# Relational graph layer with linear attention and quantised gated feed-forward network

A Trainium2 kernel in raw Bass, and a series of changes to it. Each change is traced through the code, then its result is given.

The kernel normalises 1250 node rows in ten tiles of 125, and Scalar and Vector write each tile, scaled, as a high and a low float16 half into `xgst`, from which sync stores it to `xg` in DRAM. Pool then gathers rows of `xg` by edge source into `ring`, Vector builds one-hot matrices of the destinations, and Tensor multiplies the two to sum neighbours per group of 32 nodes and relation. The same tile loop projects q, k, v and the self term, forms the softmaxed linear-attention context, and applies `relW` to the sums of the tile before. Weight passes W1, W2, WP, GU and WD follow, with operands split into high and low float32r parts. Every engine runs its own queue, ordered by counted semaphores, and SBUF stacks that are closed and reopened let later tensors reuse earlier bytes.

## The inputs

The reference program's inputs, by name, type and shape:

~~~text
x: float32 [1250, 512]
src: int32 [40000]
dst: int32 [40000]
edge_type_4: int32 [40000]
L0_gnn_self_W: float32 [512, 512]
L0_gnn_self_b: float32 [512]
L0_gnn_rel_W: float32 [4, 512, 512]
L0_gnn_rel_b: float32 [4, 512]
L0_gnn_ln1_w: float32 [512]
L0_gnn_ln1_b: float32 [512]
L0_gnn_W1: float32 [512, 1024]
L0_gnn_b1: float32 [1024]
L0_gnn_W2: float32 [1024, 512]
L0_gnn_b2: float32 [512]
L0_gnn_ln2_w: float32 [512]
L0_gnn_ln2_b: float32 [512]
L0_mix_Wq: float32 [512, 512]
L0_mix_bq: float32 [512]
L0_mix_Wk: float32 [512, 512]
L0_mix_bk: float32 [512]
L0_mix_Wv: float32 [512, 512]
L0_mix_bv: float32 [512]
L0_mix_Wp: float32 [512, 512]
L0_mix_bp: float32 [512]
L0_ffn_w_gate: float32 [1408, 512]
L0_ffn_w_up: float32 [1408, 512]
L0_ffn_w_down: float32 [512, 1408]
~~~

## The kernel

This version passes the check below. Parts that the changes do not touch are left out, as marked.

~~~python
from contextlib import ExitStack
import numpy as np
import concourse.bass as bass
from concourse import mybir
F32, F32R, F16, I32 = mybir.dt.float32, mybir.dt.float32r, mybir.dt.float16, mybir.dt.int32
ALU, ACT, AX = mybir.AluOpType, mybir.ActivationFunctionType, mybir.AxisListType
EPS = 1e-5
N, D, E, R, HEADS = 1250, 512, 40000, 4, 8
P = 128
T, NT = 10, 125
C = D // P
DH = D // HEADS
FF1, FFN = 2 * D, 1408
K1, KF = FF1 // P, FFN // P
GROUPS_PER_TILE, GW = 4, 32
G = T * GROUPS_PER_TILE
ETILES = (E + P - 1) // P
EB = (ETILES + P - 1) // P
ROUND, HALF = 10, 5
KEY = 2048
NO_DST = 4095.0
XSCALE = 1024.0
CH = [(0, 418), (418, 834), (834, 1250)]
CHW = 418
def program(nc, a, out):
    x, src, dst, typ = a["x"], a["src"], a["dst"], a["edge_type_4"]
    xg = nc.dram_tensor("xn_parts", (N, 2 * D), F16).ap()
    top = ExitStack()
    with top:
        def sem(name):
            return top.enter_context(nc.semaphore(name))
        def tensors(stack):
            return lambda name, shape, dt=F32: stack.enter_context(nc.sbuf_tensor(name, shape, dt))
        bank = [top.enter_context(nc.psum_tensor(f"bank{i}", [P, 512], F32)) for i in range(8)]
        sb = tensors(top)
        ident = sb("ident", [P, P])
        epsc = sb("epsc", [P, 1])
        bmask = sb("bmask", [P, P])
        st = ExitStack()
        sb = tensors(st)
        ctxbd = sb("ctxbd", [P, 4, P])
        ksumbd = sb("ksumbd", [P, 4, P])
        st.close()
        sb = tensors(top)
        wrawP = [sb(f"wrawP{s}", [P, C * P]) for s in range(2)]
        pair = sb("pair", [P, 2, P])
        b1c = sb("b1c", [P, K1])
        lnst = sb("lnst", [NT, T, 6])
        lnst4 = sb("lnst4", [NT, T, C, 6])
        lnmv = sb("lnmv", [NT, T, 2])
        lnsd = sb("lnsd", [NT, T])
        lnrs = sb("lnrs", [NT, T])
        st = ExitStack()
        sb = tensors(st)
        wrawA = [sb(f"wrawA{s}", [P, K1 * P]) for s in range(2)]
        tmpA = [sb(f"tmpA{s}", [P, CHW]) for s in range(2)]
        at = sb("at", [P, CHW])
        b2 = sb("b2", [NT, D])
        st.close()
        sb = tensors(top)
        yx = sb("yx", [NT, T, D])
        qs = sb("qs", [P, 5, KF])
        low = ExitStack()
        sb = tensors(low)
        xn = sb("xn", [NT, T, D])
        qT = sb("qT", [P, C, N])
        st = ExitStack()
        sb = tensors(st)
        wstage = sb("wstage", [P, 3, C, D])
        xgst = sb("xgst", [NT, 2, 2 * D], F16)
        ei = sb("ei", [P, 3, EB, P], I32)
        ekey = sb("ekey", [P, EB, P])
        esrc = sb("esrc", [P, EB, P])
        edst = sb("edst", [P, EB, P])
        emin = sb("emin", [P, EB])
        emax = sb("emax", [P, EB])
        gbi = sb("gbi", [P, G + 1], I32)
        tni = sb("tni", [P, EB], I32)
        tn = sb("tn", [P, EB])
        tnr = sb("tnr", [P, EB])
        ga = sb("ga", [P, G + 1])
        gv = sb("gv", [P, EB, 2, G + 1])
        gm = sb("gm", [2 * (G + 1), 1])
        gr = sb("gr", [1, 2 * (G + 1)])
        ikey = sb("ikey", [P, P], I32)
        st.close()
        st = ExitStack()
        sb = tensors(st)
        ST = sb("ST", [P, C, R, P])
        S_sb = sb("S_sb", [P, 2, D])
# ... lines 91 to 93 left out
        kf = sb("kf", [NT, D])
        relW = sb("relW", [P, R * C, D])
        vf = sb("vf", [NT, 4, 130])
        wqkv = sb("wqkv", [P, C, 3, D])
        selfW = sb("selfW", [P, C, D])
        ring = sb("ring", [P, ROUND, 2 * D], F16)
        bcast = {n: sb("b_" + n, [NT, D]) for n in ("bq", "bk", "bv", "self_b", "ln1_w", "ln1_b")}
        relb = sb("relb", [P, D])
        xs = sb("xs", [NT, D])
        xT = sb("xT", [P, C, NT])
        oh = sb("oh", [P, 2, HALF, P], F16)
        keyT = sb("keyT", [P, EB * P])
        srcT = sb("srcT", [P, EB * P], I32)
        idx = sb("idx", [P, 2, HALF], I32)
        gb = sb("gb", [P, G + 1])
# ... lines 109 to 115 left out
        A = sb("A", [P, 4, GW])
        zero16 = sb("zero16", [P, D], F16)
        one16 = sb("one16", [P, 2], F16)
        ones = sb("ones", [P, 2])
        mxq = sb("mxq", [NT, HEADS])
# ... lines 121 to 127 left out
        rs = sb("rs", [NT, 1])
        st.close()
        st = ExitStack()
        sb = tensors(st)
        x1h = sb("x1h", [P, C, N], F32R)
        x1l = sb("x1l", [P, C, N], F32R)
        up = ExitStack()
        sb = tensors(up)
        gh = sb("gh", [P, K1, N], F32R)
        gl = sb("gl", [P, K1, N], F32R)
        whA = [sb(f"whA{s}", [P, K1 * P], F32R) for s in range(2)]
        wlA = [sb(f"wlA{s}", [P, K1 * P], F32R) for s in range(2)]
        outTA = sb("outTA", [P, N])
        up.close()
        sb = tensors(st)
        bcast2 = {n: sb("c_" + n, [NT, D]) for n in ("ln2_w", "ln2_b", "bp")}
        st.close()
        low.close()
        st = ExitStack()
        sb = tensors(st)
        hh = sb("hh", [P, KF, N], F32R)
        hl = sb("hl", [P, KF, N], F32R)
        up = ExitStack()
        sb = tensors(up)
        wrawF = [sb(f"wrawF{s}", [P, C * P]) for s in range(2)]
        wqF = [sb(f"wqF{s}", [P, C * P]) for s in range(2)]
# ... lines 154 to 170 left out
        N_CONSTS = 9
        QSTEPS = 8
        N_BOUND = 5 + 4 * EB
        s = {}
        def S(name):
            if name not in s:
                s[name] = sem(name)
            return s[name]
        xg_stored = [S("xg_stored0"), S("xg_stored1")]
        gathered = [S(f"gathered{k}") for k in range(ROUND)]
        PER_TILE = dict(
            xs_ready=1, xnT_ps=1, xT_ready=1, q_ps=1, k_ps=1, v_ps=1, self_ps=1,
            q_biased=1, k_biased=1, v_biased=1, self_added=1, q_shift=1, k_shift=1, q_exp=1, k_exp=1,
            q_soft=1, k_soft=1, qT_ps=1, qT_saved=1, ctx_done=1,
            group_done=4, S_saved=8, ST_ps=4, ST_saved=4, cnt_ready=1, A_ready=1, rel_done=1, y_ready=1,
            var_ready=1, sd_ready=1, x1_ready=1, soft_step=6, tail_step=7)
        def cur(name, i, k=1):
            return PER_TILE[name] * (i + 1) + k
        def prev(name, i):
            return PER_TILE[name] * (i + 1)
        def start_credit(eng, names):
            for n in names:
                eng.sem_inc(S(n), PER_TILE[n])
        def transposes(dst_bank, src_of, n, rows, cols, width):
            for c in range(n):
                last = nc.tensor.transpose(dst_bank[0:cols, c * width:c * width + rows], src_of(c), ident[0:rows, 0:rows])
            return last
        def bview(b, n, w):
            return b[:, 0:n * w].rearrange("p (c w) -> p c w", c=n)
        TS, QK, SPS, AGG, CTX = bank[1], (bank[2], bank[3]), bank[4], bank[5], (bank[6], bank[7])
        TP = bank[0]
        SUMT = (TS, bank[3], TS, TS)
        CNT = bank[0][:, 504:505]
        DEG = bank[0][0:NT, 506:508]
        MARK = bank[0][:, 508:509]
        CREDIT = 4
        PASS_COUNTS = dict(loaded=0) | {k: CREDIT for k in ("whi", "wlo", "mm", "wT", "quant", "outT", "backT", "backed", "used")}
# ... lines 208 to 223 left out
            def s(self, what, slot):
                return S(f"{self.name}_loaded{slot}" if what == "loaded" else f"pass_{what}{slot}")
            def cur(self, what, u, k=None):
                m = self.per[what]
                return u * m + (self.base[what] + (m if k is None else k))
            def prev(self, what, u):
                return u * self.per[what] + self.base[what]
# ... lines 231 to 237 left out
        WP = Pass("wp", 2, C, wp_src, wrawP, whA, wlA, (x1h, x1l), "mix", outT=outTA)
        GU = Pass("gu", KF, C, gu_src, wrawF, whF, wlF, (nh, nl), "gateup", q=wqF)
        WD = Pass("wd", 2, KF, wd_src, wrawD, whD, wlD, (hh, hl), "down", q=wqD, outT=outTD)
        TB = (bank[6], bank[7])
        XB = bank[3:6]
        MB = ((bank[0], bank[1], bank[2]), (bank[3], bank[4], bank[5]))
        PLO_W1 = 2 + 3 * 2 * W1.U
        ATTN_AT = [(0, 1), (1, 0), (1, 2)]
        def quant_at(p, u, sl, k):
            tiles_before = 2 * (p.base["quant"] - CREDIT)
            return u * (2 * QSTEPS) + ((tiles_before + sl + 1) * QSTEPS + k)
        def f32(v):
            return v.bitcast(F32)
        def pass_credit(eng, whats):
            for w in whats:
                for sl in range(2):
                    eng.sem_inc(S(f"pass_{w}{sl}"), CREDIT)
        CHAIN = [(p, u, sl) for p in (W2, WP) for u in range(p.U) for sl in range(2)]
        DOWN = [(WD, u, sl) for u in range(WD.U) for sl in range(2)]
        BACK = [(0, 4), (4, 8), (8, 10)]
        def tb_of(p, sl, ci):
            return (sl * len(p.chunks) + ci) % 2
        block = top.enter_context(nc.Block())
        @block.sync
        def _(sp):
            xv = x.rearrange("(t p) f -> p t f", p=NT)
            sp.dma_start(xn[0:112, :, :], xv[0:112, :, :]).then_inc(S("x_loaded"), 16)
            sp.dma_start(xn[112:NT, :, :], xv[112:NT, :, :]).then_inc(S("x_loaded"), 16)
            sp.wait_ge(S("epad"), 1)
            full = (EB - 1) * P
            rest = E // P - full
            for n, v in enumerate((src, dst, typ)):
                sp.dma_start(ei[:, n, 0:EB - 1, :], v[0:full * P].rearrange("(b t e) -> t b e", t=P, e=P)).then_inc(S("edges_loaded"), 16)
                sp.dma_start(ei[0:rest, n, EB - 1, :], v[full * P:(full + rest) * P].rearrange("(t e) -> t e", e=P)).then_inc(S("edges_loaded"), 16)
                sp.dma_start(ei[rest:rest + 1, n, EB - 1, 0:E % P], v[(full + rest) * P:E].rearrange("(t e) -> t e", t=1)).then_inc(S("edges_loaded"), 16)
            for n, m in enumerate(("q", "k", "v")):
                sp.dma_start(wstage[:, n, :, :], a["L0_mix_W" + m].rearrange("(b p) f -> p b f", p=P)).then_inc(S(f"w{m}_loaded"), 16)
            for t in range(T):
                sp.wait_ge(S("xlo_ready"), t + 1)
                sp.wait_ge(S("xhi_ready"), t + 1)
                sp.dma_start(xg[t * NT:(t + 1) * NT, :], xgst[:, t % 2, :]).then_inc(xg_stored[t % 2], 16)
            for n, v in (("bq", "L0_mix_bq"), ("bk", "L0_mix_bk"), ("bv", "L0_mix_bv"),
                         ("self_b", "L0_gnn_self_b"), ("ln1_w", "L0_gnn_ln1_w"), ("ln1_b", "L0_gnn_ln1_b")):
                sp.dma_start(bcast[n][:, :], a[v].rearrange("(o f) -> o f", o=1).broadcast_to([NT, D])).then_inc(S("biases_loaded"), 16)
            for r in range(R):
                sp.dma_start(relb[r * GW:(r + 1) * GW, :], a["L0_gnn_rel_b"][r:r + 1, :].broadcast_to([GW, D])).then_inc(S("biases_loaded"), 16)
            sp.dma_start(selfW[:, :, :], a["L0_gnn_self_W"].rearrange("(c p) f -> p c f", p=P)).then_inc(S("selfW_loaded"), 16)
            sp.dma_start(b1c[:, :], a["L0_gnn_b1"].rearrange("(c p) -> p c", p=P), allow_slow_non_contiguous=True).then_inc(S("biases_loaded"), 16)
            sp.wait_ge(S("wT_ps"), 3 * C)
            sp.wait_ge(S("bound_int"), 1)
            sp.wait_ge(S("edge_out"), 2)
            sp.wait_ge(S("consts_vec"), N_CONSTS)
            for k in range(2):
                sp.wait_ge(xg_stored[k], 16 * T // 2)
            sp.dma_start(relW[:, :, :], a["L0_gnn_rel_W"].rearrange("r (c p) f -> p (r c) f", p=P)).then_inc(S("relW_loaded"), 16)
            def load(p, u, sl):
                sp.wait_ge(p.s(p.raw_free, sl), p.prev(p.raw_free, u))
                dst_ap = p.raw[sl][:, 0:p.K * P]
                if not p.transposed:
                    dst_ap = dst_ap.rearrange("p (k f) -> p k f", k=p.K)
                sp.dma_start(dst_ap, p.src(u, sl)).then_inc(p.s("loaded", sl), 16)
            def load_pass(p):
                with sp.Fori(0, p.U) as u:
                    for sl in range(2):
                        load(p, u, sl)
            def row(v):
                return a[v].rearrange("(o f) -> o f", o=1).broadcast_to([NT, D])
# ... lines 305 to 310 left out
            for sl in range(2):
                sp.wait_ge(W2.s("wlo", sl), W2.cur("wlo", W2.U - 1))
            sp.dma_start(yx[0:112, :, :], xv[0:112, :, :]).then_inc(S("x_again"), 16)
            sp.dma_start(yx[112:NT, :, :], xv[112:NT, :, :]).then_inc(S("x_again"), 16)
            for sl in range(2):
                sp.wait_ge(W2.s("mm", sl), W2.cur("mm", W2.U - 1))
# ... lines 317 to 335 left out
        def _(pool):
            pool.sem_inc(S("plo"), 2)
            pass_credit(pool, ["quant"])
            nc.gpsimd.memset(ident[:, :], 0.0).then_inc(S("consts_mem"), 1)
            nc.gpsimd.memset(bmask[:, :], 0.0).then_inc(S("consts_mem"), 1)
            pool.wait_ge(S("consts_mem"), 2)
            nc.gpsimd.affine_select(out=ident[:, :], in_=ident[:, :], compare_op=ALU.not_equal, fill=1.0, base=0,
                                    pattern=[[-1, P]], channel_multiplier=1).then_inc(S("consts_iota"), 1)
            nc.gpsimd.iota(gbi[:, 0:G], pattern=[[NT, T], [GW, 4]], base=0, channel_multiplier=0).then_inc(S("consts_iota"), 1)
            nc.gpsimd.memset(gbi[:, G:G + 1], N).then_inc(S("consts_iota"), 1)
            nc.gpsimd.iota(tni[:, :], pattern=[[P, EB]], base=0, channel_multiplier=1).then_inc(S("consts_iota"), 1)
            nc.gpsimd.iota(ikey[:, :], pattern=[[KEY, R], [1, GW]], base=0, channel_multiplier=0).then_inc(S("consts_iota"), 1)
            nc.gpsimd.iota(gmi[:, :, :], pattern=[[-1, 4], [0, GW]], base=0, channel_multiplier=1).then_inc(S("consts_iota"), 1)
            pool.wait_ge(S("bound_int"), 1)
            pool.wait_ge(S("edge_out"), 2)
            for k in range(2):
                pool.wait_ge(xg_stored[k], 16 * T // 2)
            n = pool.alloc_register("gather_round")
            pool.reg_mov(n, 0)
            with pool.Fori(0, G) as g:
                lo = pool.value_load(bounds[0:1, bass.ds(g, 1)], min_val=0, max_val=ETILES)
                hi = pool.value_load(bounds[0:1, bass.ds(g + (G + 1), 1)], min_val=0, max_val=ETILES)
                with pool.Fori(lo, hi, ROUND) as tb:
                    m = pool.snap(n, min_val=0, max_val=G * 33)
                    for h in range(2):
                        pool.wait_ge(S("slots_used"), m * ROUND + HALF * (h + 1))
                        nc.gpsimd.tensor_copy(idx[:, h, :], srcT[:, bass.ds(tb + HALF * h, HALF)]).then_inc(S("idx_ready"), 1)
                        pool.wait_ge(S("idx_ready"), m * 2 + (h + 1))
                        pool.sem_inc(S("pool_passed"), 1)
                        for k in range(HALF):
                            slot = HALF * h + k
                            nc.gpsimd.indirect_dma_start(
                                out=ring[:, slot, :], out_offset=None, in_=xg[:, :],
                                in_offset=bass.IndirectOffsetOnAxis(ap=idx[:, h, k:k + 1], axis=0)).then_inc(gathered[slot], 16)
                    pool.reg_add(n, n, 1)
            G_ = nc.gpsimd
            with pool.Fori(0, W1.U) as u:
                for sl in range(2):
                    for ch, (n0, n1) in enumerate(CH):
                        g = (bass.ds(2 * u + sl, 1), slice(n0, n1))
                        pool.wait_ge(S("phi"), 6 * u + (3 * sl + ch + 1))
                        G_.tensor_tensor(gl[:, g[0], g[1]].rearrange("p o n -> p (o n)"), tmpA[(3 * sl + ch) % 2][:, 0:n1 - n0],
                                         f32(gh[:, g[0], g[1]]).rearrange("p o n -> p (o n)"), ALU.subtract).then_inc(S("plo"), 1)
            pool.wait_ge(S("b2_loaded"), 16)
            pool.wait_ge(S("x1c_ps"), T)
            for t in range(T):
                G_.tensor_tensor(xn[:, t, :], xn[:, t, :], b2[:, :], ALU.add).then_inc(S("b2_added"), 1)
            for pr in range(C):
                pool.wait_ge(S("attn_hi"), pr + 1)
                G_.tensor_tensor(x1l[:, pr, :], qT[:, pr, :], f32(x1h[:, pr, :]), ALU.subtract).then_inc(S("attn_lo"), 1)
            pool.wait_ge(S("bias2_loaded"), 48)
            G_.tensor_tensor(bcast2["bp"][:, :], bcast2["bp"][:, :], bcast2["ln2_b"][:, :], ALU.add).then_inc(S("bias_sum"), 1)
            pool.wait_ge(S("bias_sum"), 1)
            def quantised(p, u, sl):
                pool.wait_ge(S("quant_step"), quant_at(p, u, sl, QSTEPS))
                w, wq = p.raw[sl][:, 0:p.K * P], p.q[sl][:, 0:p.K * P]
                G_.tensor_tensor(wq, wq, w, ALU.add).then_inc(p.s("quant", sl), 1)
            for t in range(T):
                pool.wait_ge(S("ln2_scaled"), t + 1)
                G_.tensor_tensor(xn[:, t, :], xn[:, t, :], bcast2["bp"][:, :], ALU.add).then_inc(S("ln2_ready"), 1)
            quantised(GU, 0, 0)
            quantised(GU, 0, 1)
            def gateup(u, last):
# ... lines 399 to 403 left out
                for ch, (n0, n1) in enumerate(CH):
                    pool.wait_ge(S("sil"), 3 * u + (ch + 1))
                    G_.tensor_tensor(hl[:, bass.ds(u, 1), n0:n1].rearrange("p o n -> p (o n)"), sg[ch][:, 0:n1 - n0],
                                     f32(hh[:, bass.ds(u, 1), n0:n1]).rearrange("p o n -> p (o n)"), ALU.subtract).then_inc(S("plo"), 1)
            with pool.Fori(0, GU.U - 1) as u:
                gateup(u, False)
            gateup(GU.U - 1, True)
# ... lines 411 to 415 left out
        def _(act):
            start_credit(act, ["xs_ready", "xT_ready", "q_exp", "k_exp", "qT_saved", "S_saved", "ST_saved", "sd_ready"])
            pass_credit(act, ["whi", "outT", "used"])
            act.wait_ge(S("ln0_stats"), T + 1)
            nc.scalar.activation(lnsd[:, :], lnmv[:, :, 1], ACT.Sqrt, bias=epsc[0:NT, 0:1]).then_inc(S("ln0_sd"), 1)
            def save_w(n, c):
                act.wait_ge(S("wT_ps"), n * C + c + 1)
                nc.scalar.copy(wqkv[:, c, n, :], bank[(n * C + c) % 4][:, :]).then_inc(S("wT_saved"), 1)
            for n in range(2):
                for c in range(C):
                    save_w(n, c)
            for t in range(T):
                act.wait_ge(S("xn_rows"), t + 1)
                if t >= 2:
                    act.wait_ge(xg_stored[t % 2], 16 * (t // 2))
                nc.scalar.activation(xgst[:, t % 2, 0:D], xn[:, t, :], ACT.Identity, scale=XSCALE).then_inc(S("xhi_ready"), 1)
            for c in range(C):
                save_w(2, c)
            def copy_rows(t):
                nc.scalar.copy(xs[:, :], xn[:, bass.ds(t, 1), :].rearrange("p o f -> p (o f)")).then_inc(S("xs_ready"), 1)
            def tail_sd(i):
                act.wait_ge(S("var_ready"), cur("var_ready", i))
                nc.scalar.activation(sd[:, :], mv[:, 1:2], ACT.Sqrt, bias=epsc[0:NT, 0:1]).then_inc(S("sd_ready"), 1)
            def tile(i, first):
                def save_S(j):
                    act.wait_ge(S("group_done"), cur("group_done", i, j + 1))
                    if j == 0:
                        act.wait_ge(S("cnt_ready"), prev("cnt_ready", i))
                    nc.scalar.copy(cntb[:, j:j + 1], CNT).then_inc(S("S_saved"), 1)
                    nc.scalar.activation(S_sb[:, j % 2, :], SPS[:, :], ACT.Copy, scale=1.0 / XSCALE).then_inc(S("S_saved"), 1)
                def save_ST(j):
                    act.wait_ge(S("ST_ps"), cur("ST_ps", i, j + 1))
                    nc.scalar.copy(ST[:, :, :, GW * j:GW * (j + 1)],
                                   SUMT[j][:, :].rearrange("p (c t d) -> p c t d", c=C, t=R)).then_inc(S("ST_saved"), 1)
                save_S(0)
                save_S(1)
                act.wait_ge(S("xnT_ps"), cur("xnT_ps", i))
                act.wait_ge(S("self_ps"), prev("self_ps", i))
                nc.scalar.copy(xT[:, :, :], bview(TP, C, NT)).then_inc(S("xT_ready"), 1)
                if not first:
                    act.wait_ge(S("rel_done"), cur("rel_done", i - 1))
                save_ST(0)
                save_ST(1)
                if not first:
                    tail_sd(i - 1)
                save_S(2)
                act.wait_ge(S("q_shift"), cur("q_shift", i))
                nc.scalar.activation(qf[:, :], qf[:, :], ACT.Exp).then_inc(S("q_exp"), 1)
                act.wait_ge(S("k_shift"), cur("k_shift", i))
                nc.scalar.activation(kf[:, :], kf[:, :], ACT.Exp).then_inc(S("k_exp"), 1)
                save_ST(2)
                save_S(3)
                act.wait_ge(S("qT_ps"), cur("qT_ps", i))
                nc.scalar.copy(qT[:, :, bass.ds(i * NT, NT)], bview(TP, C, NT)).then_inc(S("qT_saved"), 1)
                save_ST(3)
# ... lines 471 to 518 left out
            def no_work(p, u, sl):
                pass
# ... lines 521 to 538 left out
            def pair_operands(u):
                act.wait_ge(S("attn_ps"), 3 * u + 3)
                nc.scalar.copy(pair[:, 0, :], ksumbd[:, bass.ds(u, 1), :].rearrange("p o f -> p (o f)"))
                nc.scalar.copy(pair[:, 1, :], ctxbd[:, bass.ds(u, 1), :].rearrange("p o f -> p (o f)")).then_inc(S("pair_ready"), 1)
# ... lines 543 to 554 left out
            def beside_chain(p, u, sl):
                if p is WP and (u, sl) == (0, 0):
                    act.wait_ge(S("ln2_rs"), 1)
                    for t in range(T):
                        nc.scalar.activation(xn[:, t, :], xn[:, t, :], ACT.Copy, scale=lnrs[:, t:t + 1]).then_inc(S("ln2_scaled"), 1)
            pair_operands(0)
            weights_hi(W1, 0, 0)
# ... lines 562 to 575 left out
        def _(pe):
# ... lines 577 to 591 left out
            transposes(bank[4], lambda b: ekey[:, b, :], EB, P, P, P)
            transposes(bank[5], lambda b: esrc[:, b, :], EB, P, P, P).then_inc(S("edge_T"), 1)
            pe.wait_ge(S("bound_val"), N_BOUND)
            W2G = 2 * (G + 1)
            transposes(bank[6], lambda b: gv[:, b, :, :].rearrange("p a g -> p (a g)"), EB, P, W2G, P).then_inc(S("bound_T"), 1)
            pe.wait_ge(S("bound_max"), 1)
            nc.tensor.transpose(bank[7][0:1, 0:W2G], gm[:, 0:1], ident[0:W2G, 0:W2G]).then_inc(S("bound_T"), 1)
# ... lines 599 to 607 left out
            def relations(i, r0, r1):
                for r in range(r0, r1):
                    for c in range(C):
                        nc.tensor.matmul(AGG[0:NT, :], ST[:, c, r, 0:NT], relW[:, r * C + c, :], start=r + c == 0, stop=False)
            def relation_biases(i):
                pe.wait_ge(S("A_ready"), cur("A_ready", i))
                av = A[:, :, :].rearrange("p g d -> p (g d)")[:, 0:NT]
                nc.tensor.matmul(AGG[0:NT, :], av, relb[:, :], start=False, stop=True)
                nc.tensor.matmul(DEG, av, ones[:, :], start=True, stop=True, skip_group_check=True).then_inc(S("rel_done"), 1)
            def tile(i, first):
                def neighbours(j):
# ... lines 619 to 641 left out
                    nc.tensor.matmul(MARK, zero16[:, 0:P], zero16[:, 0:1], start=False, stop=True,
                                     skip_group_check=True).then_inc(S("group_done"), 1)
                def sums_T(j):
                    pe.wait_ge(S("S_saved"), 2 * (i * 4 + j) + 10)
                    transposes(SUMT[j], lambda c: S_sb[:, j % 2, c * P:(c + 1) * P], C, P, P, P).then_inc(S("ST_ps"), 1)
                def project(b, w, name):
                    for c in range(C):
                        last = nc.tensor.matmul(b[0:NT, :], xT[:, c, :], w(c), start=c == 0, stop=c == C - 1)
                    last.then_inc(S(name), 1)
# ... lines 651 to 678 left out
                pe.wait_ge(S("k_biased"), cur("k_biased", i))
                project(QK[1], lambda c: selfW[:, c, :], "self_ps")
                pe.wait_ge(S("k_soft"), cur("k_soft", i))
                pe.wait_ge(S("v_biased"), cur("v_biased", i))
                for pr in range(4):
                    last = nc.tensor.matmul(CTX[pr // 2][:, 130 * (pr % 2):130 * (pr % 2) + 130], kf[:, pr * P:(pr + 1) * P], vf[:, pr, :],
                                            start=False, stop=True, skip_group_check=True)
                last.then_inc(S("ctx_done"), 1)
                pe.wait_ge(S("ST_saved"), cur("ST_saved", i, 3))
                sums_T(3)
            pe.wait_ge(S("selfW_loaded"), 16)
            tile(0, True)
            pe.wait_ge(S("relW_loaded"), 16)
            pe.wait_ge(S("biases_loaded"), 16 * 11)
            with pe.Fori(1, T) as i:
                pe.wait_ge(S("ST_saved"), prev("ST_saved", i))
                tile(i, False)
            pe.wait_ge(S("ST_saved"), cur("ST_saved", T - 1, 4))
            relations(T - 1, 0, R)
            relation_biases(T - 1)
            def to_columns(name, ready, ch):
                t0 = 0 if ch == 0 else -(-CH[ch - 1][1] // NT)
                t1_ = -(-CH[ch][1] // NT)
                for t in range(t0, t1_):
                    ready(t)
                    if t >= 3:
                        pe.wait_ge(S(name + "_hi"), t - 2)
                        pe.wait_ge(S(name + "_lo"), t - 2)
                    transposes(XB[t % 3], lambda c: xn[:, t, c * P:(c + 1) * P], C, NT, P, NT).then_inc(S(name + "_ps"), 1)
                for part in ("_hi", "_lo"):
                    pe.wait_ge(S(name + part), t1_)
# ... lines 710 to 739 left out
            def nothing(*_):
                pass
            def products(p, u, sl, before=nothing, amid=nothing, after=nothing):
                for ch, (n0, n1) in enumerate(CH):
# ... lines 744 to 751 left out
                    for kc in range(p.K):
                        ws = slice(kc * P, (kc + 1) * P)
                        for wgt, mov in ((p.h, p.act[0]), (p.h, p.act[1]), (p.l, p.act[0])):
                            last = nc.tensor.matmul(MB[sl][ch][:, 0:w], wgt[sl][:, ws], mov[:, kc, n0:n1],
# ... lines 756 to 782 left out
                def weights_at(*tile_):
                    return dict(after=lambda ch: weights_T2(*tile_, 0) if ch == 1 else None,
                                amid=lambda ch: weights_T2(*tile_, 1) if ch == 2 else None)
                def body(u, last, before=nothing):
                    products(p, u, 0, before, **weights_at(p, u, 1))
                    products(p, u, 1, **weights_at(*(following if last else (p, u + 1, 0))))
# ... lines 789 to 809 left out
            def before_w1(ch):
                to_columns("x1c", x1_tile_ready, ch)
                if ch == 1:
                    pe.wait_ge(S("ctx_bd_ready"), 1)
            def x1_tile_ready(t):
                pe.wait_ge(S("x1_ready"), cur("x1_ready", t))
                if t == 2:
                    pe.wait_ge(S("y_ready"), cur("y_ready", T - 1))
            def before_w2(ch):
                pe.wait_ge(S("phi"), 3 * 2 * W1.U - 2 + ch)
                pe.wait_ge(S("plo"), PLO_W1 - 2 + ch)
            def before_wp(ch):
                if ch == 0:
                    pe.wait_ge(S("attn_hi"), C)
                    pe.wait_ge(S("attn_lo"), C)
            def before_gu(ch):
                to_columns("n3c", lambda t: pe.wait_ge(S("n3_rows"), t + 1), ch)
            def before_wd(ch):
                missing = 2 if ch == 0 else 0
                pe.wait_ge(S("sil"), 3 * GU.U - missing)
                pe.wait_ge(S("plo"), PLO_W1 + 3 * GU.U - missing)
# ... lines 831 to 838 left out
        def _(dve):
            V = nc.vector
# ... lines 841 to 847 left out
            V.memset(epsc[:, :], EPS)
            V.memset(ei[:, 0, EB - 1, :], 0)
            V.memset(ei[:, 2, EB - 1, :], 0)
            V.memset(ei[:, 1, EB - 1, :], int(NO_DST)).then_inc(S("epad"), 1)
            def const(ins):
                ins.then_inc(S("consts_vec"), 1)
# ... lines 854 to 858 left out
            const(V.tensor_copy(gb[:, :], gbi[:, :]))
            const(V.tensor_copy(iotaK[:, :], ikey[:, :]))
            const(V.tensor_copy(gmask[:, :, :], gmi[:, :, :]))
            dve.wait_ge(S("consts_vec"), 7)
            for q in range(4):
                quad = gmask[GW * q:GW * (q + 1), :, :]
                last = V.tensor_scalar(quad, quad, float(GW * q), None, ALU.is_equal)
            const(last)
            dve.wait_ge(S("consts_mem"), 2)
            V.memset(bmask[0:DH, 0:DH], 1.0)
            const(V.memset(bmask[DH:P, DH:P], 1.0))
            V.memset(vf[:, :, P:130], 1.0)
            dve.wait_ge(S("x_loaded"), 32)
            for t in range(T):
                V.bn_stats(lnst[:, t, :], xn[:, t, :]).then_inc(S("ln0_stats"), 1)
            dve.wait_ge(S("ln0_stats"), T)
            for t in range(T):
                last = V.bn_aggr(lnmv[:, t, :], lnst[:, t, :])
            last.then_inc(S("ln0_stats"), 1)
            dve.wait_ge(S("edges_loaded"), 16 * 9)
            V.scalar_tensor_tensor(ekey[:, :, :], ei[:, 2, :, :], float(KEY), ei[:, 1, :, :], ALU.mult, ALU.add).then_inc(S("edge_prep"), 1)
            V.tensor_copy(esrc[:, :, :], ei[:, 0, :, :]).then_inc(S("edge_prep"), 1)
            bv = [0]
            def bound(ins, wait=True):
                bv[0] += 1
                ins.then_inc(S("bound_val"), 1)
                if wait:
                    dve.wait_ge(S("bound_val"), bv[0])
# ... lines 887 to 890 left out
            bound(V.tensor_scalar(tnr[:, :], tn[:, :], -1.0, 400.0, ALU.mult, ALU.add))
            for b in range(EB):
                bound(V.tensor_scalar(ga[:, :], gb[:, :], emin[:, b:b + 1], None, ALU.is_ge))
                bound(V.scalar_tensor_tensor(ga[:, :], gb[:, :], emax[:, b:b + 1], ga[:, :], ALU.is_le, ALU.mult))
# ... lines 895 to 900 left out
            for t in range(T):
                V.tensor_scalar(xn[:, t, :], xn[:, t, :], lnmv[:, t, 0:1], lnrs[:, t:t + 1], ALU.subtract, ALU.mult).then_inc(S("xn_rows"), 1)
            dve.wait_ge(S("edge_T"), 1)
            V.tensor_copy(keyT[:, :], bank[4][:, 0:EB * P]).then_inc(S("edge_out"), 1)
            V.tensor_copy(srcT[:, :], bank[5][:, 0:EB * P]).then_inc(S("edge_out"), 1)
            dve.wait_ge(S("bound_T"), 1)
            V.reduce_max(gm[:, :], bank[6][0:2 * (G + 1), 0:EB * P], AX.X).then_inc(S("bound_max"), 1)
            dve.wait_ge(S("bound_T"), 2)
            V.tensor_scalar(gr[:, :], bank[7][0:1, 0:2 * (G + 1)], -1.0, 400.0, ALU.mult, ALU.add).then_inc(S("bound_row"), 1)
            dve.wait_ge(S("bound_row"), 1)
            V.tensor_scalar(bounds[:, 0:G + 1], gr[:, 0:G + 1], float(ETILES - 1), None, ALU.min)
            V.tensor_copy(bounds[:, G + 1:], bank[7][0:1, G + 1:2 * (G + 1)]).then_inc(S("bound_int"), 1)
            for t in range(T):
                dve.wait_ge(S("xhi_ready"), t + 1)
                V.scalar_tensor_tensor(xgst[:, t % 2, D:2 * D], xn[:, t, :], XSCALE, xgst[:, t % 2, 0:D],
                                       ALU.mult, ALU.subtract).then_inc(S("xlo_ready"), 1)
            n = dve.alloc_register("onehot_round")
            dve.reg_mov(n, 0)
            def onehots(g):
                lo = dve.value_load(bounds[0:1, bass.ds(g, 1)], min_val=0, max_val=ETILES)
                hi = dve.value_load(bounds[0:1, bass.ds(g + (G + 1), 1)], min_val=0, max_val=ETILES)
                m = dve.snap(n, min_val=0, max_val=G * 33)
                dve.wait_ge(S("oh_ready"), m * 2 + 2)
                V.tensor_scalar(iotaG[:, :], iotaK[:, :], gb[:, bass.ds(g, 1)], None, ALU.add).then_inc(S("iotaG_ready"), 1)
                with dve.Fori(lo, hi, ROUND) as tb:
                    m = dve.snap(n, min_val=0, max_val=G * 33)
                    for h in range(2):
                        dve.wait_ge(S("slots_used"), m * ROUND + HALF * (h + 1))
                        dve.wait_ge(S("iotaG_ready"), g + 1)
                        V.tensor_tensor(oh[:, h, :, :], iotaG[:, :].rearrange("p (o c) -> p o c", o=1).broadcast_to([P, HALF, P]),
                                        keyT[:, bass.ds(tb + HALF * h, HALF)].rearrange("p (k o) -> p k o", o=1).broadcast_to([P, HALF, P]),
                                        ALU.is_equal).then_inc(S("oh_ready"), 1)
                    dve.reg_add(n, n, 1)
            dve.wait_ge(S("edge_out"), 2)
            dve.wait_ge(S("bound_int"), 1)
            for k in range(2):
                dve.wait_ge(xg_stored[k], 16 * T // 2)
            dve.wait_ge(S("wT_ps"), 3 * C)
            dve.wait_ge(S("biases_loaded"), 16 * 11)
            onehots(0)
            def heads(v):
                return v[:, :].rearrange("p (h e) -> p h e", h=HEADS)
            def over(v):
                return v[:, :].rearrange("p (h o) -> p h o", o=1).broadcast_to([NT, HEADS, DH])
            def tail(i):
                dve.wait_ge(S("rel_done"), cur("rel_done", i))
                V.tensor_scalar(rdeg[:, :], DEG[:, 0:1], 1.0, None, ALU.max).then_inc(S("tail_step"), 1)
                dve.wait_ge(S("tail_step"), cur("tail_step", i, 2))
                V.reciprocal(rdeg[:, :], rdeg[:, :]).then_inc(S("tail_step"), 1)
# ... lines 950 to 962 left out
                dve.wait_ge(S("tail_step"), cur("tail_step", i, 7))
                V.tensor_tensor(xn[:, bass.ds(i, 1), :].rearrange("p o f -> p (o f)"), y1[:, :], bcast["ln1_b"][:, :],
                                ALU.add).then_inc(S("x1_ready"), 1)
            def tile(i, first):
                def shifted(b, name, z, mx, k):
                    dve.wait_ge(S(name + "_ps"), cur(name + "_ps", i))
                    V.tensor_tensor(z[:, :], b[0:NT, :], bcast["b" + name][:, :], ALU.add).then_inc(S(name + "_biased"), 1)
                    dve.wait_ge(S(name + "_biased"), cur(name + "_biased", i))
                    V.reduce_max(mx[:, :], heads(z), AX.X).then_inc(S("soft_step"), 1)
                    dve.wait_ge(S("soft_step"), cur("soft_step", i, k))
                    V.tensor_tensor(heads(z), heads(z), over(mx), ALU.subtract).then_inc(S(name + "_shift"), 1)
                def normed(name, z, sm, k):
                    dve.wait_ge(S(name + "_exp"), cur(name + "_exp", i))
                    V.reduce_sum(sm[:, :], heads(z), AX.X).then_inc(S("soft_step"), 1)
                    dve.wait_ge(S("soft_step"), cur("soft_step", i, k))
                    V.reciprocal(sm[:, :], sm[:, :]).then_inc(S("soft_step"), 1)
                    dve.wait_ge(S("soft_step"), cur("soft_step", i, k + 1))
                    V.tensor_tensor(heads(z), heads(z), over(sm), ALU.mult).then_inc(S(name + "_soft"), 1)
                onehots(i * 4 + 1)
                onehots(i * 4 + 2)
                if not first:
                    tail(i - 1)
                onehots(i * 4 + 3)
                dve.wait_ge(S("qT_ps"), prev("qT_ps", i))
                shifted(QK[0], "q", qf, mxq, 1)
                dve.wait_ge(S("ctx_done"), prev("ctx_done", i))
                shifted(QK[1], "k", kf, mxk, 2)
                normed("q", qf, smq, 3)
                normed("k", kf, smk, 5)
                onehots(i * 4 + 4)
                dve.wait_ge(S("v_ps"), cur("v_ps", i))
                V.tensor_tensor(vf[:, :, 0:P], QK[0][0:NT, :].rearrange("p (a b) -> p a b", a=4),
                                bcast["bv"][:, :].rearrange("p (a b) -> p a b", a=4), ALU.add).then_inc(S("v_biased"), 1)
                dve.wait_ge(S("self_ps"), cur("self_ps", i))
                V.tensor_tensor(t1[:, :], QK[1][0:NT, :], bcast["self_b"][:, :], ALU.add).then_inc(S("self_added"), 1)
                dve.wait_ge(S("self_added"), cur("self_added", i))
                V.tensor_tensor(t1[:, :], t1[:, :], xn[:, bass.ds(i, 1), :].rearrange("p o f -> p (o f)"), ALU.add).then_inc(S("tail_step"), 1)
                dve.wait_ge(S("S_saved"), cur("S_saved", i, 8))
                V.transpose(cntT[:, :], cntb[:, :]).then_inc(S("cnt_ready"), 1)
                dve.wait_ge(S("cnt_ready"), cur("cnt_ready", i))
                V.tensor_tensor(A[:, :, :], gmask[:, :, :], cntT[:, :].rearrange("p (o d) -> p o d", o=1).broadcast_to([P, 4, GW]),
                                ALU.mult).then_inc(S("A_ready"), 1)
# ... lines 1005 to 1014 left out
            def columns_lo(name, hi, lo, t):
                dve.wait_ge(S(name + "_hi"), t + 1)
                nodes = slice(t * NT, (t + 1) * NT)
                V.tensor_tensor(lo[:, :, nodes], bview(XB[t % 3], C, NT), f32(hi[:, :, nodes]), ALU.subtract).then_inc(S(name + "_lo"), 1)
            def weights_lo(p, u, sl):
                for ci, (k0, k1) in enumerate(p.chunks):
                    dve.wait_ge(p.s("whi", sl), p.cur("whi", u, ci + 1))
                    source = TB[tb_of(p, sl, ci)][:, 0:(k1 - k0) * P] if p.transposed else p.raw[sl][:, 0:p.K * P]
                    V.tensor_tensor(p.l[sl][:, k0 * P:k1 * P], source, f32(p.h[sl][:, k0 * P:k1 * P]), ALU.subtract).then_inc(p.s("wlo", sl), 1)
# ... lines 1024 to 1081 left out
            def no_work(p, u, sl):
                pass
# ... lines 1084 to 1104 left out
            def step(ins, wait=False):
                lc[0] += 1
                ins.then_inc(S("ln2_step"), 1)
                if wait:
                    dve.wait_ge(S("ln2_step"), lc[0])
            def add_ln2(t0, t1_):
                for t in range(t0, t1_):
                    dve.wait_ge(S("ln2_ready"), t + 1)
                    V.tensor_tensor(yx[:, t, :], yx[:, t, :], xn[:, t, :], ALU.add).then_inc(S("ln2_done"), 1)
            def chunk_stats(p, u, sl, rows):
                c = 2 * u + sl
# ... lines 1116 to 1118 left out
            def aggregate(name):
                for t in range(T):
                    V.bn_aggr(lnmv[:, t, :], lnst4[:, t, :, :]).then_inc(S(name), 1)
# ... lines 1122 to 1160 left out
            def n3_rows(t):
                V.tensor_scalar(xn[:, t, :], yx[:, t, :], lnmv[:, t, 0:1], lnrs[:, t:t + 1],
                                ALU.subtract, ALU.mult).then_inc(S("n3_rows"), 1)
# ... lines 1164 to 1174 left out
INPUTS = ("x", "src", "dst", "edge_type_4", "L0_gnn_self_W", "L0_gnn_self_b", "L0_gnn_rel_W", "L0_gnn_rel_b", "L0_gnn_ln1_w",
# ... lines 1176 to 1178 left out
def kernel(**inputs):
# ... lines 1180 to 1183 left out
    for name in INPUTS:
        v = np.ascontiguousarray(inputs[name])
        arrays[name] = v
        aps[name] = nc.dram_tensor(name, v.shape, mybir.dt.from_np(v.dtype), kind="ExternalInput").ap()
    out = nc.dram_tensor("out", (N, D), F32, kind="ExternalOutput").ap()
# ... lines 1189 to 1192 left out
~~~

## The check

Each version is built for the chip and then run in the instruction-level simulator with its race detector on. The run must end, and the outputs must be finite and agree with the reference within bounds. A version can fail by a data race (a PSUM bank conflict among them), a semaphore race, a deadlock, NaN or inf, wrong values, a read of memory that it has not written, or a refusal by the build. The simulator fills memory that was never written with NaN and refuses most reads of bytes that still belong to an earlier tile.

## Change 1, to the kernel above

~~~diff
--- before.py
+++ after.py
@@ -57,6 +57,9 @@
         at = sb("at", [P, CHW])
         b2 = sb("b2", [NT, D])
         st.close()
+        st = ExitStack()
+        xgst = tensors(st)("xgst", [NT, T, 2 * D], F16)
+        st.close()
         sb = tensors(top)
         yx = sb("yx", [NT, T, D])
         qs = sb("qs", [P, 5, KF])
@@ -67,11 +70,9 @@
         st = ExitStack()
         sb = tensors(st)
         wstage = sb("wstage", [P, 3, C, D])
-        xgst = sb("xgst", [NT, 2, 2 * D], F16)
         ei = sb("ei", [P, 3, EB, P], I32)
         ekey = sb("ekey", [P, EB, P])
         esrc = sb("esrc", [P, EB, P])
-        edst = sb("edst", [P, EB, P])
         emin = sb("emin", [P, EB])
         emax = sb("emax", [P, EB])
         gbi = sb("gbi", [P, G + 1], I32)
@@ -261,8 +262,10 @@
         @block.sync
         def _(sp):
             xv = x.rearrange("(t p) f -> p t f", p=NT)
-            sp.dma_start(xn[0:112, :, :], xv[0:112, :, :]).then_inc(S("x_loaded"), 16)
-            sp.dma_start(xn[112:NT, :, :], xv[112:NT, :, :]).then_inc(S("x_loaded"), 16)
+            for h in range(2):
+                ts = slice(h * T // 2, (h + 1) * T // 2)
+                sp.dma_start(xn[0:112, ts, :], xv[0:112, ts, :]).then_inc(S(f"x_loaded{h}"), 16)
+                sp.dma_start(xn[112:NT, ts, :], xv[112:NT, ts, :]).then_inc(S(f"x_loaded{h}"), 16)
             sp.wait_ge(S("epad"), 1)
             full = (EB - 1) * P
             rest = E // P - full
@@ -272,10 +275,6 @@
                 sp.dma_start(ei[rest:rest + 1, n, EB - 1, 0:E % P], v[(full + rest) * P:E].rearrange("(t e) -> t e", t=1)).then_inc(S("edges_loaded"), 16)
             for n, m in enumerate(("q", "k", "v")):
                 sp.dma_start(wstage[:, n, :, :], a["L0_mix_W" + m].rearrange("(b p) f -> p b f", p=P)).then_inc(S(f"w{m}_loaded"), 16)
-            for t in range(T):
-                sp.wait_ge(S("xlo_ready"), t + 1)
-                sp.wait_ge(S("xhi_ready"), t + 1)
-                sp.dma_start(xg[t * NT:(t + 1) * NT, :], xgst[:, t % 2, :]).then_inc(xg_stored[t % 2], 16)
             for n, v in (("bq", "L0_mix_bq"), ("bk", "L0_mix_bk"), ("bv", "L0_mix_bv"),
                          ("self_b", "L0_gnn_self_b"), ("ln1_w", "L0_gnn_ln1_w"), ("ln1_b", "L0_gnn_ln1_b")):
                 sp.dma_start(bcast[n][:, :], a[v].rearrange("(o f) -> o f", o=1).broadcast_to([NT, D])).then_inc(S("biases_loaded"), 16)
@@ -283,13 +282,20 @@
                 sp.dma_start(relb[r * GW:(r + 1) * GW, :], a["L0_gnn_rel_b"][r:r + 1, :].broadcast_to([GW, D])).then_inc(S("biases_loaded"), 16)
             sp.dma_start(selfW[:, :, :], a["L0_gnn_self_W"].rearrange("(c p) f -> p c f", p=P)).then_inc(S("selfW_loaded"), 16)
             sp.dma_start(b1c[:, :], a["L0_gnn_b1"].rearrange("(c p) -> p c", p=P), allow_slow_non_contiguous=True).then_inc(S("biases_loaded"), 16)
+            for h in range(2):
+                ts = slice(h * T // 2, (h + 1) * T // 2)
+                sp.wait_ge(S("xlo_ready"), (h + 1) * T // 2)
+                sp.wait_ge(S("xhi_ready"), (h + 1) * T // 2)
+                sp.dma_start(xg.rearrange("(t p) f -> p t f", p=NT)[:, ts, :], xgst[:, ts, :]).then_inc(xg_stored[h], 16)
             sp.wait_ge(S("wT_ps"), 3 * C)
             sp.wait_ge(S("bound_int"), 1)
             sp.wait_ge(S("edge_out"), 2)
             sp.wait_ge(S("consts_vec"), N_CONSTS)
             for k in range(2):
-                sp.wait_ge(xg_stored[k], 16 * T // 2)
-            sp.dma_start(relW[:, :, :], a["L0_gnn_rel_W"].rearrange("r (c p) f -> p (r c) f", p=P)).then_inc(S("relW_loaded"), 16)
+                sp.wait_ge(xg_stored[k], 16)
+            for r in range(R):
+                sp.wait_ge(S("group_done"), cur("group_done", 0, r + 1))
+                sp.dma_start(relW[:, r * C:(r + 1) * C, :], a["L0_gnn_rel_W"][r].rearrange("(c p) f -> p c f", p=P)).then_inc(S("relW_loaded"), 16)
             def load(p, u, sl):
                 sp.wait_ge(p.s(p.raw_free, sl), p.prev(p.raw_free, u))
                 dst_ap = p.raw[sl][:, 0:p.K * P]
@@ -349,7 +355,7 @@
             pool.wait_ge(S("bound_int"), 1)
             pool.wait_ge(S("edge_out"), 2)
             for k in range(2):
-                pool.wait_ge(xg_stored[k], 16 * T // 2)
+                pool.wait_ge(xg_stored[k], 16)
             n = pool.alloc_register("gather_round")
             pool.reg_mov(n, 0)
             with pool.Fori(0, G) as g:
@@ -426,9 +432,7 @@
                     save_w(n, c)
             for t in range(T):
                 act.wait_ge(S("xn_rows"), t + 1)
-                if t >= 2:
-                    act.wait_ge(xg_stored[t % 2], 16 * (t // 2))
-                nc.scalar.activation(xgst[:, t % 2, 0:D], xn[:, t, :], ACT.Identity, scale=XSCALE).then_inc(S("xhi_ready"), 1)
+                nc.scalar.activation(xgst[:, t, 0:D], xn[:, t, :], ACT.Identity, scale=XSCALE).then_inc(S("xhi_ready"), 1)
             for c in range(C):
                 save_w(2, c)
             def copy_rows(t):
@@ -688,7 +692,7 @@
                 sums_T(3)
             pe.wait_ge(S("selfW_loaded"), 16)
             tile(0, True)
-            pe.wait_ge(S("relW_loaded"), 16)
+            pe.wait_ge(S("relW_loaded"), 16 * R)
             pe.wait_ge(S("biases_loaded"), 16 * 11)
             with pe.Fori(1, T) as i:
                 pe.wait_ge(S("ST_saved"), prev("ST_saved", i))
@@ -868,8 +872,9 @@
             V.memset(bmask[0:DH, 0:DH], 1.0)
             const(V.memset(bmask[DH:P, DH:P], 1.0))
             V.memset(vf[:, :, P:130], 1.0)
-            dve.wait_ge(S("x_loaded"), 32)
             for t in range(T):
+                if t % (T // 2) == 0:
+                    dve.wait_ge(S(f"x_loaded{t // (T // 2)}"), 32)
                 V.bn_stats(lnst[:, t, :], xn[:, t, :]).then_inc(S("ln0_stats"), 1)
             dve.wait_ge(S("ln0_stats"), T)
             for t in range(T):
~~~

The change gives xgst a slot per tile in bytes shared with wrawA and yx, drops edst, loads x and stores xg in two halves, and loads relW per relation. Two things are to be checked: whether Vector writes the low half of every xgst slot that the stores read, and whether every count awaited on xg_stored by sync, Pool and Vector is reached by the stores issued.

Vector's line still reads `V.scalar_tensor_tensor(xgst[:, t % 2, D:2 * D], xn[:, t, :], XSCALE, xgst[:, t % 2, 0:D],`, so its ten trips write the low halves of slots 0 and 1 five times each, while the stores read slots 0 to 9. The trip t = 2 rewrites the bytes of t = 0. Its one wait, `xhi_ready` at 3, comes from activations that now await only `xn_rows`, which Vector posts before this loop. The deleted `act.wait_ge(xg_stored[t % 2], 16 * (t // 2))` had linked the two trips through the store and `xlo_ready`. Vector's latest wait on its own work by then, `bound_row`, also precedes the first write. The two writes of slot 0 are unordered: a data race on `xgst`.

Each half store adds 16 to its own `xg_stored[h]`. Sync and Pool await 16, but Vector still awaits `16 * T // 2`, which is 80, so it would park before `onehots(0)`. That wait follows the `xgst` loop, so the race is met first. Even with the writes landing in queue order, the `scalar_tensor_tensor` line leaves the low halves of slots 2 to 9 unfilled.

Verdict: it fails with a data race.

Result: the version failed with a data race.

~~~text
RaceCondition: Single-core race (core 0)
WRITE(xgst) without proper synchronization with prior op WRITE(xgst) which is DVE instruction #75, but this WRITE is only synchronized with DVE instructions through #72.
Prior Instruction I-4325 : DVE TensorScalarPtr wait:S[xhi_ready]>=1 out=[dt.float16@xgst_set+512:[[10240, 125], [1, 512]]] in=[dt.float32@xn_set:[[5120, 125], [1, 512]], 1024, dt.float16@xgst_set:[[10240, 125], [1, 512]]] op0=AluOpType.mult reverse0=False op1=AluOpType.subtract reverse1=False apply_transpose=False is_tensor_scalar_addr=False is_scalar_tensor_tensor=True is_tensor_tensor_scan=False negate_second_output=False  update:S[xlo_ready]++1
[cut]
~~~

## Change 2, to the kernel above

~~~diff
--- before.py
+++ after.py
@@ -57,6 +57,9 @@
         at = sb("at", [P, CHW])
         b2 = sb("b2", [NT, D])
         st.close()
+        st = ExitStack()
+        xgst = tensors(st)("xgst", [NT, T, 2 * D], F16)
+        st.close()
         sb = tensors(top)
         yx = sb("yx", [NT, T, D])
         qs = sb("qs", [P, 5, KF])
@@ -67,11 +70,9 @@
         st = ExitStack()
         sb = tensors(st)
         wstage = sb("wstage", [P, 3, C, D])
-        xgst = sb("xgst", [NT, 2, 2 * D], F16)
         ei = sb("ei", [P, 3, EB, P], I32)
         ekey = sb("ekey", [P, EB, P])
         esrc = sb("esrc", [P, EB, P])
-        edst = sb("edst", [P, EB, P])
         emin = sb("emin", [P, EB])
         emax = sb("emax", [P, EB])
         gbi = sb("gbi", [P, G + 1], I32)
@@ -261,8 +262,10 @@
         @block.sync
         def _(sp):
             xv = x.rearrange("(t p) f -> p t f", p=NT)
-            sp.dma_start(xn[0:112, :, :], xv[0:112, :, :]).then_inc(S("x_loaded"), 16)
-            sp.dma_start(xn[112:NT, :, :], xv[112:NT, :, :]).then_inc(S("x_loaded"), 16)
+            for h in range(2):
+                ts = slice(h * T // 2, (h + 1) * T // 2)
+                sp.dma_start(xn[0:112, ts, :], xv[0:112, ts, :]).then_inc(S(f"x_loaded{h}"), 16)
+                sp.dma_start(xn[112:NT, ts, :], xv[112:NT, ts, :]).then_inc(S(f"x_loaded{h}"), 16)
             sp.wait_ge(S("epad"), 1)
             full = (EB - 1) * P
             rest = E // P - full
@@ -272,10 +275,6 @@
                 sp.dma_start(ei[rest:rest + 1, n, EB - 1, 0:E % P], v[(full + rest) * P:E].rearrange("(t e) -> t e", t=1)).then_inc(S("edges_loaded"), 16)
             for n, m in enumerate(("q", "k", "v")):
                 sp.dma_start(wstage[:, n, :, :], a["L0_mix_W" + m].rearrange("(b p) f -> p b f", p=P)).then_inc(S(f"w{m}_loaded"), 16)
-            for t in range(T):
-                sp.wait_ge(S("xlo_ready"), t + 1)
-                sp.wait_ge(S("xhi_ready"), t + 1)
-                sp.dma_start(xg[t * NT:(t + 1) * NT, :], xgst[:, t % 2, :]).then_inc(xg_stored[t % 2], 16)
             for n, v in (("bq", "L0_mix_bq"), ("bk", "L0_mix_bk"), ("bv", "L0_mix_bv"),
                          ("self_b", "L0_gnn_self_b"), ("ln1_w", "L0_gnn_ln1_w"), ("ln1_b", "L0_gnn_ln1_b")):
                 sp.dma_start(bcast[n][:, :], a[v].rearrange("(o f) -> o f", o=1).broadcast_to([NT, D])).then_inc(S("biases_loaded"), 16)
@@ -283,12 +282,17 @@
                 sp.dma_start(relb[r * GW:(r + 1) * GW, :], a["L0_gnn_rel_b"][r:r + 1, :].broadcast_to([GW, D])).then_inc(S("biases_loaded"), 16)
             sp.dma_start(selfW[:, :, :], a["L0_gnn_self_W"].rearrange("(c p) f -> p c f", p=P)).then_inc(S("selfW_loaded"), 16)
             sp.dma_start(b1c[:, :], a["L0_gnn_b1"].rearrange("(c p) -> p c", p=P), allow_slow_non_contiguous=True).then_inc(S("biases_loaded"), 16)
+            for h in range(2):
+                ts = slice(h * T // 2, (h + 1) * T // 2)
+                sp.wait_ge(S("xlo_ready"), (h + 1) * T // 2)
+                sp.wait_ge(S("xhi_ready"), (h + 1) * T // 2)
+                sp.dma_start(xg.rearrange("(t p) f -> p t f", p=NT)[:, ts, :], xgst[:, ts, :]).then_inc(xg_stored[h], 16)
             sp.wait_ge(S("wT_ps"), 3 * C)
             sp.wait_ge(S("bound_int"), 1)
             sp.wait_ge(S("edge_out"), 2)
             sp.wait_ge(S("consts_vec"), N_CONSTS)
             for k in range(2):
-                sp.wait_ge(xg_stored[k], 16 * T // 2)
+                sp.wait_ge(xg_stored[k], 16)
             sp.dma_start(relW[:, :, :], a["L0_gnn_rel_W"].rearrange("r (c p) f -> p (r c) f", p=P)).then_inc(S("relW_loaded"), 16)
             def load(p, u, sl):
                 sp.wait_ge(p.s(p.raw_free, sl), p.prev(p.raw_free, u))
@@ -349,7 +353,7 @@
             pool.wait_ge(S("bound_int"), 1)
             pool.wait_ge(S("edge_out"), 2)
             for k in range(2):
-                pool.wait_ge(xg_stored[k], 16 * T // 2)
+                pool.wait_ge(xg_stored[k], 16)
             n = pool.alloc_register("gather_round")
             pool.reg_mov(n, 0)
             with pool.Fori(0, G) as g:
@@ -426,9 +430,7 @@
                     save_w(n, c)
             for t in range(T):
                 act.wait_ge(S("xn_rows"), t + 1)
-                if t >= 2:
-                    act.wait_ge(xg_stored[t % 2], 16 * (t // 2))
-                nc.scalar.activation(xgst[:, t % 2, 0:D], xn[:, t, :], ACT.Identity, scale=XSCALE).then_inc(S("xhi_ready"), 1)
+                nc.scalar.activation(xgst[:, t, 0:D], xn[:, t, :], ACT.Identity, scale=XSCALE).then_inc(S("xhi_ready"), 1)
             for c in range(C):
                 save_w(2, c)
             def copy_rows(t):
@@ -868,8 +870,9 @@
             V.memset(bmask[0:DH, 0:DH], 1.0)
             const(V.memset(bmask[DH:P, DH:P], 1.0))
             V.memset(vf[:, :, P:130], 1.0)
-            dve.wait_ge(S("x_loaded"), 32)
             for t in range(T):
+                if t % (T // 2) == 0:
+                    dve.wait_ge(S(f"x_loaded{t // (T // 2)}"), 32)
                 V.bn_stats(lnst[:, t, :], xn[:, t, :]).then_inc(S("ln0_stats"), 1)
             dve.wait_ge(S("ln0_stats"), T)
             for t in range(T):
@@ -912,7 +915,7 @@
             V.tensor_copy(bounds[:, G + 1:], bank[7][0:1, G + 1:2 * (G + 1)]).then_inc(S("bound_int"), 1)
             for t in range(T):
                 dve.wait_ge(S("xhi_ready"), t + 1)
-                V.scalar_tensor_tensor(xgst[:, t % 2, D:2 * D], xn[:, t, :], XSCALE, xgst[:, t % 2, 0:D],
+                V.scalar_tensor_tensor(xgst[:, t, D:2 * D], xn[:, t, :], XSCALE, xgst[:, t, 0:D],
                                        ALU.mult, ALU.subtract).then_inc(S("xlo_ready"), 1)
             n = dve.alloc_register("onehot_round")
             dve.reg_mov(n, 0)
@@ -934,7 +937,7 @@
             dve.wait_ge(S("edge_out"), 2)
             dve.wait_ge(S("bound_int"), 1)
             for k in range(2):
-                dve.wait_ge(xg_stored[k], 16 * T // 2)
+                dve.wait_ge(xg_stored[k], 16)
             dve.wait_ge(S("wT_ps"), 3 * C)
             dve.wait_ge(S("biases_loaded"), 16 * 11)
             onehots(0)
~~~

The change gives xgst a slot per tile in a region opened before yx, drops edst, loads x in two halves and stores xg with two DMAs. Two things are to be checked: whether both stores have finished reading xgst before wrawA, tmpA, b2 or yx is written over it, and whether each half's store waits for all of its tiles through xhi_ready and xlo_ready.

`xgst` takes 20,480 bytes a partition from the place where `wrawA` and `yx` begin, exactly the span of `yx`. Each store is one DMA with its own semaphore, and the full 16 means its data has landed (Trainium skill, DMA: Bandwidth & Descriptors). Sync awaits both counts above `def load` and `def row`, so the loads those helpers build and the two `yx` loads are issued later. Pool awaits both before its gather loop, and Vector before `onehots(0)`. Scalar's exponential of q in tile 0 needs `q_shift` at 2, which Vector posts past that wait. The printed lines before these points write none of `wrawA`, `tmpA`, `at`, `b2` and `yx`, and writes that follow them come after both reads. The bias and `selfW` loads now stand before the stores; their tensors come after `relW` in their stack, past the roughly 34,500 bytes from `wstage` to `ikey`, and `b1c` is in the outer stack.

Scalar fills `xgst[:, t, 0:D]`; Vector awaits `xhi_ready` at t + 1, reads that half and fills `xgst[:, t, D:2 * D]`. Both queues are strict FIFO, so 5 covers tiles 0 to 4 and 10 covers all. Store h awaits `(h + 1) * T // 2` on both semaphores. Each slot is filled once, so no reuse wait is needed. `x_loaded0` and `x_loaded1` each receive two DMAs of 16, matching Vector's 32.

Verdict: it passes the check.

Result: the version passed the check.

## Change 3, on top of change 2

~~~diff
--- before.py
+++ after.py
@@ -275,6 +275,10 @@
                 sp.dma_start(ei[rest:rest + 1, n, EB - 1, 0:E % P], v[(full + rest) * P:E].rearrange("(t e) -> t e", t=1)).then_inc(S("edges_loaded"), 16)
             for n, m in enumerate(("q", "k", "v")):
                 sp.dma_start(wstage[:, n, :, :], a["L0_mix_W" + m].rearrange("(b p) f -> p b f", p=P)).then_inc(S(f"w{m}_loaded"), 16)
+            for t in range(T):
+                sp.wait_ge(S("xlo_ready"), t + 1)
+                sp.wait_ge(S("xhi_ready"), t + 1)
+                sp.dma_start(xg[t * NT:(t + 1) * NT, :], xgst[:, t % 2, :]).then_inc(xg_stored[t % 2], 16)
             for n, v in (("bq", "L0_mix_bq"), ("bk", "L0_mix_bk"), ("bv", "L0_mix_bv"),
                          ("self_b", "L0_gnn_self_b"), ("ln1_w", "L0_gnn_ln1_w"), ("ln1_b", "L0_gnn_ln1_b")):
                 sp.dma_start(bcast[n][:, :], a[v].rearrange("(o f) -> o f", o=1).broadcast_to([NT, D])).then_inc(S("biases_loaded"), 16)
~~~

The change adds, before the bias loads, a loop that stores each tile's rows of xg from xgst[:, t % 2, :] and increments xg_stored[t % 2], keeping the two half stores. Two things are to be checked: whether a count of 16 on each xg_stored semaphore means that both half stores have landed, and whether the two writes of each xg row are ordered.

The added loop gives each `xg_stored` semaphore five increments of 16, and a half store gives it a sixth, so the count can climb to 96. Pool awaits 16. The half stores stand last, behind ten bias broadcasts, `selfW` and `b1c`, while the store of t = 0 alone can bring `xg_stored[0]` to 16. Sync issues t = 2 and t = 4 after `xlo_ready` and `xhi_ready` only, so several can be in flight. With 125 partitions a DMA uses 5 engines and the sequencer writes the other 11 at once (Trainium skill, DMA: Bandwidth & Descriptors); two in flight show 22 with no row landed. The value 16 names no one DMA: a semaphore race at Pool's wait.

Each `xg` row is now written by a tile store and a half store, and the printed lines between them are loads and waits on `xlo_ready` and `xhi_ready`, which do not order the two writes. For t of 2 or more the tile store even sends tile 0 or 1. That second fault comes later: `bound_int` and `edge_out` precede Vector's first `xlo_ready`, so Pool can reach its wait while the loop still stores.

Verdict: it fails with a semaphore race.

Result: the version failed with a semaphore race.

~~~text
SemaphoreRace: Pool (I-254) waits for semaphore $100 xg_stored0 >= 16, which can be met by SP (I-71) (incremented it to 16) and also by SP (I-83) (incremented it to 48): on hardware the wait may pass after either.
~~~

## Change 4, to the kernel above

~~~diff
--- before.py
+++ after.py
@@ -288,7 +288,7 @@
             sp.wait_ge(S("edge_out"), 2)
             sp.wait_ge(S("consts_vec"), N_CONSTS)
             for k in range(2):
-                sp.wait_ge(xg_stored[k], 16 * T // 2)
+                sp.wait_ge(xg_stored[k], 16)
             sp.dma_start(relW[:, :, :], a["L0_gnn_rel_W"].rearrange("r (c p) f -> p (r c) f", p=P)).then_inc(S("relW_loaded"), 16)
             def load(p, u, sl):
                 sp.wait_ge(p.s(p.raw_free, sl), p.prev(p.raw_free, u))
@@ -349,7 +349,7 @@
             pool.wait_ge(S("bound_int"), 1)
             pool.wait_ge(S("edge_out"), 2)
             for k in range(2):
-                pool.wait_ge(xg_stored[k], 16 * T // 2)
+                pool.wait_ge(xg_stored[k], 16)
             n = pool.alloc_register("gather_round")
             pool.reg_mov(n, 0)
             with pool.Fori(0, G) as g:
~~~

The change lowers the count that the sync and Pool queues await on each xg_stored semaphore from 16 * T // 2 to 16. Two things are to be checked: whether the relW load can overwrite no xgst bytes that a store has still to read, and whether every row of xg has been stored when Pool issues its first gather.

Ten stores feed two semaphores, five each, up to 80. Scalar refills slot `t % 2` only after `act.wait_ge(xg_stored[t % 2], 16 * (t // 2))`, so once sync has seen `xhi_ready` at 10, stores 0 to 7 have landed and stores 8 and 9 may still be reading `xgst`. A wait for 16 adds nothing to that. `xgst` and `relW` come from stacks that reuse one region, so wherever their bytes meet, the `relW` load is not held behind the last two reads. That is one fault.

For Pool, 16 on the two semaphores is reached by t = 0 and t = 1, which is 250 of 1250 rows. `bound_int` and `edge_out` are posted before Vector's `xlo_ready` loop, `slots_used` counts ring slots, and `idx_ready` counts index copies. The gather reads `in_=xg[:, :]` at any source row, while sync's queue still writes rows from 250 on; only a completion semaphore orders a DMA on Pool's queue after the stores on sync's queue (Trainium skill, DMA: Bandwidth & Descriptors). This data race on `xg` is met first, because Pool is released after two stores, and sync reaches `relW` only after issuing all ten.

Verdict: it fails with a data race.

Result: the version failed with a data race.

~~~text
RaceCondition: Single-core race (core 0)
READ(xn_parts) without proper synchronization with prior op WRITE(xn_parts) that updates xg_stored1 to 32, but this READ only waited on xg_stored1 >= 16. Both are SDMA packets (numbered per (queue, engine) ring, over the whole run, in the order their producers registered them): prior is packets on HWDGE queue of SP (qSPDynamicHW) engines 0,1,2,3,4 (#17 on engine 0); current is packet #0 on SWDGE queue 0 (qPoolDynamic) engine 0: different DMA queues, and nothing but a waited semaphore orders packets across queues. Remedy: wait the earlier DMA's semaphore before issuing the later one.
[cut]
~~~

## Change 5, on top of change 2

~~~diff
--- before.py
+++ after.py
@@ -293,7 +293,9 @@
             sp.wait_ge(S("consts_vec"), N_CONSTS)
             for k in range(2):
                 sp.wait_ge(xg_stored[k], 16)
-            sp.dma_start(relW[:, :, :], a["L0_gnn_rel_W"].rearrange("r (c p) f -> p (r c) f", p=P)).then_inc(S("relW_loaded"), 16)
+            for r in range(R):
+                sp.wait_ge(S("group_done"), cur("group_done", 0, r + 1))
+                sp.dma_start(relW[:, r * C:(r + 1) * C, :], a["L0_gnn_rel_W"][r].rearrange("(c p) f -> p c f", p=P)).then_inc(S("relW_loaded"), 16)
             def load(p, u, sl):
                 sp.wait_ge(p.s(p.raw_free, sl), p.prev(p.raw_free, u))
                 dst_ap = p.raw[sl][:, 0:p.K * P]
@@ -690,7 +692,7 @@
                 sums_T(3)
             pe.wait_ge(S("selfW_loaded"), 16)
             tile(0, True)
-            pe.wait_ge(S("relW_loaded"), 16)
+            pe.wait_ge(S("relW_loaded"), 16 * R)
             pe.wait_ge(S("biases_loaded"), 16 * 11)
             with pe.Fori(1, T) as i:
                 pe.wait_ge(S("ST_saved"), prev("ST_saved", i))
~~~

The change splits the relW load into one DMA per relation, each issued after a group_done count of tile 0, and raises the Tensor queue's relW_loaded wait to 16 * R. Two things are to be checked: whether tile 0 reaches all four group_done counts without anything sync issues after those waits, and whether that relW_loaded count covers every slice that relations reads.

`group_done` counts 4 per tile, so `cur("group_done", 0, r + 1)` is 5, 6, 7 and 8, the same counts Scalar's `save_S(j)` awaits in tile 0. Tensor enters tile 0 after `selfW_loaded`, Pool gathers after both `xg_stored` reach 16, and Vector starts `onehots(0)` after `biases_loaded` reaches 176. The two stores, the `selfW` load and the eleven bias loads all stand above the new loop on sync. Scalar's `rel_done` wait and Vector's `tail(i - 1)` sit under `if not first:`, and Tensor awaits `relW_loaded` only after `tile(0, True)`. The four counts therefore arrive without `relW`, and sync passes.

DMA r fills planes `r * C:(r + 1) * C`, four each, so four DMAs cover 0 to 15. `relations` reads `r * C + c` with r and c up to 3, the same sixteen. Each DMA adds 16, and 64 needs every increment of all four in whatever order they finish. That wait precedes the loop over tiles 1 to 9 and `relations(T - 1, 0, R)`. Sync's waits on `wT_ps`, `bound_int`, `edge_out` and `consts_vec` still precede every write of `relW`, so the reused bytes are free.

Verdict: it passes the check.

Result: the version passed the check.
